# A change to a kernel

A Trainium2 kernel in raw Bass. Each change is traced through the code before it is run; then its result is given, and at the end why.

## The inputs

The reference program's inputs, by name, type and shape:

~~~text
L0_attn_x: float32 [8, 512, 256]
L0_attn_qkv_w: float32 [768, 256]
L0_attn_qkv_b: float32 [768]
L0_attn_w1w: float32 [64, 256]
L0_attn_w2w: float32 [64, 256]
L0_attn_r1w: float32 [64, 256]
L0_attn_r2w: float32 [64, 256]
L0_attn_memv_w: float32 [256, 256]
L0_attn_memv_b: float32 [256]
L0_attn_memg_w: float32 [16, 256]
L0_attn_memg_b: float32 [16]
L0_attn_mem_scale: float32 [16]
L0_attn_iter_mix: float32 []
L0_attn_out_w: float32 [256, 256]
L0_attn_out_b: float32 [256]
L0_attn_decay_logits: float32 [16]
L0_ffn_w1: float32 [4, 256, 1024]
L0_ffn_b1: float32 [4, 1024]
L0_ffn_w2: float32 [4, 1024, 256]
L0_ffn_b2: float32 [4, 256]
L0_ffn_wr: float32 [256, 4]
L0_ffn_br: float32 [4]
~~~

## The kernel

This version passes the check below. Parts that the changes do not touch are left out, as marked.

~~~python
from contextlib import ExitStack
import numpy as np
import concourse.bass as bass
from concourse import mybir
F32, F16, BF16, I32 = mybir.dt.float32, mybir.dt.float16, mybir.dt.bfloat16, mybir.dt.int32
ACT = mybir.ActivationFunctionType
ALU = mybir.AluOpType
AX = mybir.AxisListType
P = 128
B, T, D, H = 8, 512, 256, 16
DH = D // H
KC = D // P
C = T // P
NP2 = H // 2
NL = 6
W_SCALE = 64.0
M_SCALE = 2048.0
SCORE_SCALE = DH ** -0.5 / (W_SCALE * W_SCALE)
NEG = -1.0e30
COL_QK, COL_VM, COL_W1, COL_LN = 0, 512, 1024, 1088
COL_END = 1296
LN_EPS = 1e-5
# ... lines 23 to 25 left out
HC = F // P
ROWS = 256
# ... lines 28 to 30 left out
ROW = D + 4
BLOCKS = N // P
GROUPS = [(0, 8), (8, 16), (16, 24), (24, 28), (28, BLOCKS)]
CHUNK = 1024
RAW_B = range(4, 10)
CHUNKS = 4
def stages_of_a_step():
    shorter = {
# ... lines 39 to 51 stand in the diff
        13: [],
    }
    maxima = {1: 3, 2: 5, 3: 6, 4: 2, 5: 3, 6: 6, 7: 5, 8: 5, 9: 3, 10: 2}
    order, piece, top = [], 0, 0
    for n in range(14):
        scores = [("scores", piece + q) for q in range((4, 4, 2)[n % 3] if n < 12 else 0)]
        piece += len(scores)
        tops = [("maxima", top + q) for q in range(maxima.get(n, 0))]
# ... lines 60 to 64 left out
        lists = [x for x in (scores, tops, shorter[n], values) if x]
# ... lines 66 to 69 left out
    for h in range(H):
        order.insert(order.index(("maxima", h + 22)) + 1, ("flip", h))
# ... lines 72 to 89 stand in the diff
        self.k, self.a, self.b = k, a, b
    def __add__(self, m):
# ... lines 92 to 125 left out
    def stand(self, i):
        if isinstance(i, Count):
            self.eng.nop(nofuse=True)
def attention_and_ffn(nc, x_tok, x_tr, w_proj, qk_bias, v_bias, mem_bias, gate_bias, mem_scale, iter_mix, decay_logits, w_out,
                      out_bias, w_route, b_route, w_1, b_1, w_2, b_2, out):
    ctx = ExitStack()
    with ctx:
        sb = lambda name, shape, dt: ctx.enter_context(nc.sbuf_tensor(name, shape, dt))
        ps = lambda name: ctx.enter_context(nc.psum_tensor(name, [P, 512], F32))
        sem = lambda name: ctx.enter_context(nc.semaphore(name))
# ... lines 136 to 158 left out
        decay_t, at = carve(arena_a, at, (H, 2 * P), F32)
        mv_even, at = carve(arena_a, at, (C, D), F32)
        probs, after_probs = carve(arena_b, 0, (10, T), F32)
        w_stage, _ = carve(arena_b, 0, (KC, COL_END), F32)
        w_hi, at = carve(arena_b, after_probs, (KC, COL_END), F16)
        w_lo, at = carve(arena_b, at, (KC, COL_END), F16)
        x_f, at = carve(arena_b, at, (KC, T), F32)
# ... lines 166 to 169 left out
        qk_parts, at = carve(arena_b, at, (4, 2, T), F16)
        v_aug, at = carve(arena_b, at, (C, H, 32), F32)
        w_ffn, _ = carve(arena_a, 0, (E * CHUNKS * 2 * CHUNK,), F16)
        w_by_expert = w_ffn.rearrange("p (e w) -> p e w", e=E)
        w_raw, _ = carve(arena_a, 2 * 4 * CHUNK, (E * CHUNKS, CHUNK), F32)
# ... lines 175 to 178 left out
        at = 0
# ... lines 180 to 186 left out
        g_32, at = carve(arena_b, at, (4, ROWS), F32)
        base, at = carve(arena_b, at, (E, D), F32)
        c_all, at = carve(arena_b, at, (E, D), F32)
        assert at <= after_raw
        b2_all, at = carve(arena_b, after_raw, (E, D), F32)
        tau, at = carve(arena_b, at, (TABLE,), F32)
        over, at = carve(arena_b, at, (TABLE,), F32)
        in_expert, at = carve(arena_b, at, (TABLE,), F32)
        tokens_of, at = carve(arena_b, at, (TABLE,), F32)
        rows_to, at = carve(arena_b, at, (TABLE,), F32)
        past, at = carve(arena_b, at, (E - 1, TABLE,), F32)
        tab_f, at = carve(arena_b, at, (3, TABLE,), F32)
        tab_i, at = carve(arena_b, at, (2, TABLE,), I32)
        b1_now, at = carve(arena_b, at, (2, HC,), F32)
        gate_now, at = carve(arena_b, at, (2, 2,), F32)
        gate_part, at = carve(arena_b, at, (3, 2,), F32)
        token_now, at = carve(arena_b, at, (2, 2,), I32)
        c_sum, at = carve(arena_b, at, (D,), F32)
        bst_f, at = carve(arena_b, at, (BLOCKS, 6), F32)
        mean_var_f, at = carve(arena_b, at, (BLOCKS, 2), F32)
        rs_f, at = carve(arena_b, at, (4, BLOCKS), F32)
        shift_f, at = carve(arena_b, at, (BLOCKS,), F32)
        n_tok, at = carve(arena_b, at, (E,), I32)
        n_int, at = carve(arena_b, at, (E,), I32)
        starts, at = carve(arena_b, at, (E + 1,), F32)
        assert at <= 59552
        fin, at = carve(arena_a, 0, (BLOCKS, D), F32)
# ... lines 214 to 219 stand in the diff
        v_b = sb("v_b", [P, KC], F32)
        mem_b = sb("mem_b", [P, D], F32)
# ... lines 222 to 224 left out
        out_b = sb("out_b", [P, D], F32)
# ... lines 226 to 239 left out
        res_of = [sb(f"res{n}", [P, C, ROW], F32) for n in range(2)]
# ... lines 241 to 254 left out
        sg = sb("sg", [P, 2, H * C], F32)
# ... lines 256 to 262 stand in the diff
        zs = sb("zs", [P, C, D], F32)
# ... lines 264 to 267 left out
        mean_var = sb("mean_var", [P, C, 2], F32)
        rs = sb("rs", [P, 4, C], F32)
        shift = sb("shift", [P, C], F32)
        h_tab = o_t[0:H, 0:2, :].rearrange("p a t -> p (a t)")[:, 0:P + T]
# ... lines 272 to 292 left out
        sm_ps = [ps(f"sm{n}") for n in range(3)]
        pv_ps = ps("pv")
        y_ps = [pv_ps, sm_ps[2]]
        ms_ps = [ps(f"ms{n}") for n in range(2)]
        flip_ready, flip_done = map(sem, ("flip_ready", "flip_done"))
        small_in, w_in, w_rest_in, const_in, act_const, w_hi_done, dve_const, decay_set, decay_chain, tab_out, tab_in, rows_init = map(sem, (
            "small_in", "w_in", "w_rest_in", "const_in", "act_const", "w_hi_done", "dve_const", "decay_set", "decay_chain", "tab_out", "tab_in", "rows_init"))
        ident_set, masks_set, zeroed, route_set, fill_set, fill_out = map(sem, (
            "ident_set", "masks_set", "zeroed", "route_set", "fill_set", "fill_out"))
        x_in, xhi_done, xlo_done = map(sem, ("x_in", "xhi_done", "xlo_done"))
# ... lines 303 to 310 stand in the diff
            "pool_chain", "dve_chain_n", "dve_chain_m", "dve_chain_t", "dve_chain_o", "dve_chain_g", "dve_chain_s"))
        sq_done, ninv_done, outer_done, cs_ready, cs_read, memarg_done, memexp_done = map(sem, (
            "sq_done", "ninv_done", "outer_done", "cs_ready", "cs_read", "memarg_done", "memexp_done"))
        ot_ready, ot_read, z_done, zt_ready, zt_done, op_ready, y_done = map(sem, (
# ... lines 315 to 320 stand in the diff
            "rank_in", "rank_ready", "rank_read", "gate_arg", "gate_exp", "routed", "scattered", "lg_chain"))
        slot_done, key_const = map(sem, ("slot_done", "key_const"))
        raw_in = [sem(f"raw_in{m}") for m in range(2 * E)]
        whi_done, wlo_done, ffn_const, table_done = map(sem, ("whi_done", "wlo_done", "ffn_const", "table_done"))
        gb_done, gb_hi_done, gb_lo_done, c_ready, c_read, base_done = map(sem, (
            "gb_done", "gb_hi_done", "gb_lo_done", "c_ready", "c_read", "base_done"))
        rows_x_in = [sem(f"rows_x_in{n}") for n in range(2)]
        xt_ready, xt_hi_s, xt_lo_s, row_info, u_ready, gelu_done, ghi_done, hid_done = map(sem, (
            "xt_ready", "xt_hi_s", "xt_lo_s", "row_info", "u_ready", "gelu_done", "ghi_done", "hid_done"))
        y_ready, y_read, yg_done, added, b1_set, f_chain = map(sem, ("y_ready", "y_read", "yg_done", "added", "b1_set", "f_chain"))
        fin_in = [sem(f"fin_in{n}") for n in range(len(GROUPS))]
        fin_stats, fin_chain, fin_done, fin_done_pool, out_s = map(sem, ("fin_stats", "fin_chain", "fin_done", "fin_done_pool", "out_s"))
        N_CONST_IN = 10
        N_ROWS_IN = 10
        JH = NP2 // 2
        N_TAB_IN = 2 + C
        N_TABLES = 2 * (T - 1).bit_length()
        block = ctx.enter_context(nc.Block())
        stages = stages_of_a_step()
# ... lines 340 to 346 stand in the diff
            for stage, n in stages:
                if parts.get(stage, c) and stage in mine:
                    mine[stage](n)
        def schedule(eng, step):
            step(0, 0, True, False, False)
            step(1, 1, True, True, False)
            with eng.Fori(0, (B - 4) // 2) as k:
# ... lines 354 to 373 left out
        def half(t):
            return t // 2 if isinstance(t, int) else Count(t.k, t.a // 2, t.b // 2)
        def u_bank(hc):
            return (st_ps[0], st_ps[1], sm_ps[0], sm_ps[1])[hc % 4]
        maxima_blocks = (((0, 3, 0),), ((1, 3, 0),), ((0, 2, 0), (0, 0, 3 * P)), ((1, 2, 0), (1, 0, 3 * P)), ((0, 1, 0), (1, 1, 2 * P)))
        def later(i, n):
            return (i if isinstance(i, int) else i.b) >= n
# ... lines 381 to 383 left out
        def _(sp):
# ... lines 385 to 454 left out
            def step(i, par, ab, c, t):
# ... lines 456 to 483 left out
                if isinstance(i, int) and i == B:
                    sp.wait_ge(cs_ready, 6 * B)
                    for m in (5, 6):
                        load_weights(m)
                if ab:
                    sp.wait_ge(mrow_done, n_of(2 * i + 2))
                    for p in range(2):
                        sp.dma_start(q_st[par][64 * p + 48:64 * p + 49, :, :].rearrange("o j (c t) -> o (j c) t", t=P), max_row[:, p, :]).then_inc(mrow_in, 16)
                    if before_end(i, 1):
                        rows_from_dram(i + 1, 1 - par, 1)
                if ab:
                    if t:
                        sp.wait_ge(x1_out_s, n_of(16 * (i - 1)))
                        sp.wait_ge(x1t_ready, n_of(4 * (i - 1)))
                        sp.wait_ge(scattered, n_of(128 * (i - 1)))
                        n_of.stand(i)
                    load_residual(i, par)
            sp.wait_ge(xlo_done, 1)
            load_x(1)
            rows_to_dram(0)
            sp.wait_ge(rows_init, 64)
            const_row_of_keys(0)
            for m in range(2):
                rows_from_dram(0, 0, m)
            schedule(sp, step)
            sp.wait_ge(scattered, 128 * B)
            sp.wait_ge(fill_out, 16 * (E + 1))
            sp.wait_ge(table_done, 2)
            def load_rows(t, par):
                first = sp.value_load(tab_i[0:1, 1, bass.ds(value(t), 1)], min_val=0, max_val=E * REGION - ROWS)
# ... lines 514 to 527 left out
            for g, (first, end) in enumerate(GROUPS):
# ... lines 529 to 534 left out
        @block.gpsimd
        def _(pool):
# ... lines 537 to 543 stand in the diff
                pool.wait_ge(xhi_done, n_of(b + 1))
                pool.tensor_tensor(x_lo[par][:, :, 2:], x_f[:, :, :], x_hi[par][:, :, 2:], ALU.subtract).then_inc(xlo_done, 1)
# ... lines 546 to 549 left out
            pool.wait_ge(xlo_done, 1)
# ... lines 551 to 556 stand in the diff
            def powers_of_decays():
                pool.wait_ge(decay_set, 2)
                n, done = 1, 0
                while n < T:
                    m = min(2 * n, T - 1) - n
                    for table, at in ((h_tab, P), (h_rat, 0)):
                        pool.tensor_scalar(table[:, at + n + 1:at + n + m + 1], table[:, at + 1:at + m + 1], table[:, at + n:at + n + 1],
                                           None, ALU.mult).then_inc(decay_chain, 1)
                        done += 1
                    pool.wait_ge(decay_chain, done)
# ... lines 567 to 570 left out
            def later_constants():
# ... lines 572 to 583 left out
                pool.affine_select(out=flip, in_=flip, compare_op=ALU.not_equal, fill=1.0, base=1 - P,
                                   pattern=[[1, P]], channel_multiplier=1).then_inc(route_set, 1)
# ... lines 586 to 588 left out
                pool.affine_select(out=before[:, :], in_=before[:, :], compare_op=ALU.is_ge, fill=0.0, base=-1,
                                   pattern=[[1, P]], channel_multiplier=-1).then_inc(route_set, 1)
                pool.tensor_copy(first_free[:, :], first_slot[:, :]).then_inc(route_set, 1)
                pool.tensor_copy(token[:, :], lane[:, :]).then_inc(route_set, 1)
            def step(i, par, ab, c, t):
                N_LINK = 16
                b = i - 1
                flat = pts[:, :, :, :, :].rearrange("p a h c d -> p (a h c) d")
                nl = 2 * H * C
                p1, p2 = flat[:, 0:nl, :], flat[:, nl:2 * nl, :]
# ... lines 599 to 620 stand in the diff
                        if later(i, 2):
                            pool.wait_ge(memarg_done, n_of(b))
                    if n < 6:
# ... lines 624 to 626 left out
                        pool.tensor_tensor(dst[:, :, at:at + m], two[:, :, first + 1:4],
                                           one[:, :, first:first + 1].broadcast_to([P, nl, m]), ALU.mult).then_inc(pool_chain, 1)
                    elif n == 6:
# ... lines 630 to 637 left out
                def own(n):
# ... lines 639 to 644 left out
                    elif n < 5:
# ... lines 646 to 649 left out
                        pool.tensor_tensor(outer[:, :, n - 1, :].rearrange("p h (a e) -> p h a e", a=NL),
                                           by_line(lines)[:, :, n - 1, :].unsqueeze(3).broadcast_to([P, H, NL, NL]),
                                           by_line(t2)[:, :, n - 1, :].unsqueeze(2).broadcast_to([P, H, NL, NL]), ALU.mult).then_inc(pool_chain, 1)
                    else:
                        dst, source, add = ((C, C - 1, 0), (C + 1, C, 1))[(n - 5) // 2]
                        before_it(8 + n)
                        if n % 2:
                            pool.tensor_tensor(outer[:, :, dst, :], outer[:, :, source, :],
                                               delta[:, :].unsqueeze(2).broadcast_to([P, H, NL * NL]), ALU.mult).then_inc(pool_chain, 1)
# ... lines 659 to 681 stand in the diff
            later_constants()
            schedule(pool, step)
            def tile(t, par, up, down):
                if down:
                    for m in range(2):
                        pool.wait_ge(yg_done, n_of(2 * (t - 1) + m + 1))
                        if m == 0 and later(t, 2):
                            pool.wait_ge(added, n_of(32 * (t - 1)))
                        n_of.stand(t)
                        pool.indirect_dma_start(sums, bass.IndirectOffsetOnAxis(ap=token_now[:, 1 - par, m:m + 1], axis=0),
                                                y_out[1 - par][:, m, :], None, compute_op=ALU.add).then_inc(added, 16)
            pool.wait_ge(x1_out_s, 16 * B)
            ffn_schedule(pool, tile)
            for g, (first, end) in enumerate(GROUPS):
                pool.wait_ge(fin_chain, 14 * (g + 1))
                for n in of_pool(range(first, end)):
                    pool.tensor_scalar(fin[:, n, :], fin[:, n, :], rs_f[:, 1, n:n + 1], shift_f[:, n:n + 1], ALU.mult, ALU.add).then_inc(fin_done_pool, 1)
# ... lines 699 to 704 stand in the diff
            def split_x(a, par):
                act.wait_ge(x_in, n_of(16 * a + 16))
# ... lines 707 to 709 left out
            act.activation(w_hi[:, :, 0:COL_VM], w_stage[:, :, 0:COL_VM], ACT.Copy, scale=W_SCALE).then_inc(w_hi_done, 1)
            def weights(n):
# ... lines 712 to 718 left out
            def queries(a, m):
# ... lines 720 to 723 left out
            def step(i, par, ab, c, t):
                def split_next(_):
# ... lines 726 to 728 left out
                def values_in(n):
# ... lines 730 to 733 left out
                    if n == 0 and later(i, 2):
                        act.wait_ge(pv_done, n_of(12 * b))
                    act.activation(v_aug[:, n, :, 0:DH], ms_ps[0][:, 0:D].rearrange("p (h d) -> p h d", d=DH), ACT.Copy,
                                   scale=1.0 / W_SCALE).then_inc(v_done, 1)
                    act.activation(mv_of[1 - par][:, n, :], ms_ps[0][:, D:2 * D], ACT.Copy, scale=1.0 / W_SCALE).then_inc(mv_done, 1)
                res = res_of[par]
                def normalise(n):
# ... lines 741 to 746 stand in the diff
                def z_rows(n):
# ... lines 748 to 750 left out
                def x1_rows(n):
# ... lines 752 to 754 left out
                def lines_out(n):
# ... lines 756 to 762 left out
                    act.activation(pts[:, :, :, place_of(n), :], bank[:, 0:256].rearrange("p (a h d) -> p a h d", a=4, d=4), ACT.Copy,
                                   scale=1.0 / W_SCALE).then_inc(ln_done, 1)
                def exps(piece):
                    b, g, q = i - 1, piece // 10, piece % 10
                    cls = min(q // 4, 2)
# ... lines 768 to 772 left out
                def o_out(n):
# ... lines 774 to 779 left out
                    act.activation(o_t[:, g, :], pv_ps[:, :], ACT.Copy).then_inc(o_evac, 1)
                def gate_exps(_):
                    act.wait_ge(gate_arg, n_of(i - 1))
                    act.activation(gk[:, 1, :], gk[:, 0, :], ACT.Exp).then_inc(gate_exp, 1)
                def maxima_rows(_):
                    for p in range(2):
                        act.wait_ge(mt_ready, n_of(2 * i + p + 1))
                        if p == 0 and later(i, 1):
                            act.wait_ge(mrow_in, n_of(32 * i))
                        act.activation(max_row[:, p, :], sm_ps[1 + p][0:32, 0:P], ACT.Copy, scale=-1.0 / M_SCALE).then_inc(mrow_done, 1)
# ... lines 790 to 796 stand in the diff
            act.wait_ge(w_rest_in, 16)
            act.activation(w_hi[:, :, COL_VM:], w_stage[:, :, COL_VM:], ACT.Copy, scale=W_SCALE).then_inc(w_hi_done, 1)
            act.wait_ge(dve_const, 3)
            for m in range(4):
# ... lines 801 to 806 stand in the diff
            act.activation(gelu_warm[:, :], gb[:, 0:1], ACT.Gelu)
            def rows_high(t, par):
                act.wait_ge(xt_ready, n_of(t + 1))
                if later(t, 2):
                    act.wait_ge(u_ready, n_of(HC * (t - 1)))
                act.activation(xt_hi[par], ms_ps[0][:, :].rearrange("p (k t) -> p k t", k=KC), ACT.Copy).then_inc(xt_hi_s, 1)
            def tile(t, par, up, down):
                if up:
                    act.wait_ge(b1_set, n_of(t + 1))
                    for hc in range(HC):
# ... lines 817 to 819 left out
                        act.activation(g_32[:, hc % 4, :], u_bank(hc)[:, 0:ROWS], ACT.Gelu, bias=b1_now[:, par, hc:hc + 1],
                                       scale=1.0 / W_SCALE).then_inc(gelu_done, 1)
# ... lines 822 to 830 left out
        def _(pe):
# ... lines 832 to 840 left out
            def step(i, par, ab, c, t):
# ... lines 842 to 859 left out
                def values_in(n):
# ... lines 861 to 863 left out
                def lines_in(n):
# ... lines 865 to 867 left out
                    last = project(out[:, 64:272], 1 - par, COL_LN, 208, 2 + n * P, False)
                    last.then_inc(ln_ready, 1)
                def scores(piece):
                    b, g, q = i - 1, piece // 10, piece % 10
                    ks, qs = k_st[1 - par], q_st[1 - par]
# ... lines 873 to 876 left out
                    if piece >= 2 or later(i, 2):
                        pe.wait_ge(exp_done, n_of(40 * b + piece - 1))
                    out = st_ps[piece % 2]
                    if q < 4:
                        blocks = [(4 * g + q, 0, 0)]
                    elif q < 8:
                        blocks = [(4 * g + q - 4, 1, 0), (4 * g + q - 4, 3, 3 * P)]
                    else:
# ... lines 885 to 896 stand in the diff
                            pe.wait_ge(bias_done, 1)
                    if cls == 0 and (g >= 1 or later(i, 2)):
                        pe.wait_ge(o_evac, n_of(4 * b + g))
                    out = pv_ps
                    for s, at in (((0, 0),), ((1, 0), (3, 3 * P)), ((2, 0),))[cls]:
                        for hl in range(4):
                            slot, col = (hl, 0) if cls == 0 else (4 + hl, at) if cls == 1 else (8 + hl // 2, 2 * P * (hl % 2))
                            width = T - s * P
                            last = pe.matmul(out[32 * hl:32 * hl + 32, s * P:T], v_aug[:, s, 4 * g + hl, :], probs[:, slot, col:col + width],
                                             start=cls == 0, stop=cls == 2, skip_group_check=True)
                    last.then_inc(pv_done, 1)
                def maxima(piece):
                    ks, qs, j = k_st[par], q_st[par], piece // 5
# ... lines 910 to 916 stand in the diff
                    if piece == 20:
                        pe.wait_ge(rows_in[1], n_of(16 * N_ROWS_IN * (i + 1)))
                    if piece >= 3:
# ... lines 920 to 937 stand in the diff
                    if h >= 2:
# ... lines 939 to 945 stand in the diff
                    b = i - 1
# ... lines 947 to 950 left out
                    for hl, h in enumerate(range(3 * q, min(3 * q + 3, H))):
                        pe.matmul(out[:, hl * size:(hl + 1) * size], decay_t[:, h, 0:P], outer[:, h, 0:C, :].rearrange("p c e -> p (c e)"),
                                  start=hl == 0, stop=False, skip_group_check=True)
                        last = pe.matmul(out[:, hl * size:(hl + 1) * size - NL * NL], decay_t[:, h, P:2 * P],
                                         outer[:, h, C - 1:C + 2, :].rearrange("p c e -> p (c e)"), start=False, stop=True, skip_group_check=True)
                    last.then_inc(cs_ready, 1)
                def o_to_tokens(n):
# ... lines 958 to 961 left out
                    for g in range(4):
                        last = pe.transpose(out[:, g * P:(g + 1) * P], o_t[:, g, n * P:(n + 1) * P], ident[:, :])
                    last.then_inc(ot_ready, 1)
                def z_to_rows(n):
# ... lines 966 to 968 left out
                    for kc in range(KC):
                        last = pe.transpose(out[:, kc * P:(kc + 1) * P], zs[:, n, kc * P:(kc + 1) * P], ident[:, :])
# ... lines 971 to 1083 left out
        def _(dve):
# ... lines 1085 to 1112 left out
            def deviation(mean_var, rs, k):
                var, y, h, u = (rs[:, n, :] for n in range(4))
                if k == 0:
                    return dve.tensor_scalar(var, mean_var[:, :, 1], LN_EPS, None, ALU.add)
                if k == 1:
                    return dve.tensor_scalar(h.bitcast(I32), var.bitcast(I32), 1, None, ALU.arith_shift_right)
                if k == 2:
                    return dve.tensor_scalar(y.bitcast(I32), h.bitcast(I32), -1.0, RSQRT_SEED, ALU.mult, ALU.add)
                if k == 3:
                    return dve.tensor_scalar(var, var, -0.5, None, ALU.mult)
                if k % 3 == 1:
                    return dve.tensor_tensor(u, y, y, ALU.mult)
                if k % 3 == 2:
                    return dve.tensor_tensor(h, u, var, ALU.mult)
                return dve.scalar_tensor_tensor(y, h, 1.5, y, ALU.add, ALU.mult)
            def weights(n):
# ... lines 1129 to 1132 left out
            def queries(a, m):
                dve.wait_ge(qk_hi, n_of(4 * a + m + 1))
                dve.scalar_tensor_tensor(qk_parts[:, m, 1, :], ms_ps[m % 2][:, :], qk_b[:, m:m + 1], qk_parts[:, m, 0, :],
# ... lines 1136 to 1142 stand in the diff
                    ins.then_inc(dve_chain_t, 1)
                def t_wait():
# ... lines 1145 to 1152 stand in the diff
                    b = i - 2
                    if part == 0:
                        for n in range(C):
                            dve.wait_ge(y_done, n_of(4 * b + n + 1))
                            t_chain(dve.bn_stats(bst[:, n, :], res[:, n, 0:D]))
                        for n in range(C):
                            dve.wait_ge(dve_chain_t, n_of(NT * b + n + 1))
# ... lines 1160 to 1169 stand in the diff
                NR = 19
                rl = [0]
                def r_chain(ins):
                    rl[0] += 1
                    ins.then_inc(lg_chain, 1)
                def r_wait():
                    dve.wait_ge(lg_chain, n_of(NR * (i - 2) + rl[0]))
                def choose(_):
# ... lines 1178 to 1203 left out
                def place_rows(_):
# ... lines 1205 to 1217 left out
                    dve.tensor_tensor(res[:, :, D + 2], gk[:, 0, :], res[:, :, D + 1], ALU.subtract)
                    dve.wait_ge(rank_read, n_of(2 * b + 2))
                    r_chain(dve.tensor_tensor(picked[:, :, :, :], chosen[:, :, :, :], slot_f[:, :, :].unsqueeze(1).broadcast_to([P, 2, C, E]), ALU.mult))
                    r_wait()
                    dve.tensor_reduce(slot_k[:, :, :], picked[:, :, :, :], AX.X, ALU.add).then_inc(slot_done, 1)
                    dve.wait_ge(slot_done, n_of(b + 1))
                    dve.tensor_copy(slot_i[:, par, :, :], slot_k[:, :, :]).then_inc(routed, 1)
# ... lines 1225 to 1243 stand in the diff
                    dve.wait_ge(sq_done, n_of(b + 1))
                    if not later(i, 2):
                        dve.wait_ge(tab_in, 16 * N_TAB_IN)
                    dve.tensor_reduce(n2[:, :, :].rearrange("p a l -> p (a l)"), t1[:, :, :, :].rearrange("p a l d -> p (a l) d"), AX.X, ALU.add).then_inc(dve_chain_n, 1)
# ... lines 1248 to 1260 left out
                def memory(q):
# ... lines 1262 to 1300 left out
                def o_out(n):
# ... lines 1302 to 1306 left out
                    dve.tensor_tensor(zs[:, n, :].rearrange("p (h d) -> p h d", d=DH), ot[:, :, 0:DH],
                                      rec[:, n, :].unsqueeze(2).broadcast_to([P, H, DH]), ALU.mult).then_inc(ot_read, 1)
                def z(n):
# ... lines 1310 to 1316 stand in the diff
                    b, links = i - 2, [0]
# ... lines 1318 to 1325 left out
                    g_link(dve.tensor_reduce(gated[:, :], sg2[:, 0, :].rearrange("p (h c) -> p c h", c=C), AX.X, ALU.add))
# ... lines 1327 to 1333 stand in the diff
                queries(0, m)
            dve.wait_ge(gb_hi_done, 1)
            dve.tensor_tensor(gb_lo[:, :], gb[:, :], gb_hi[:, :], ALU.subtract).then_inc(gb_lo_done, 1)
            dve.wait_ge(bias_ready, 1)
            dve.tensor_tensor(out_b[:, :], out_b[:, :], pv_ps[:, 0:D], ALU.add).then_inc(bias_done, 1)
# ... lines 1339 to 1525 left out
~~~

## The check

Each version is built for the chip and then run in the instruction-level simulator with its race detector on. The run must end, and the outputs must be finite and agree with the reference within bounds. A version can fail by a data race, a semaphore race, a deadlock, NaN or inf, wrong values, a read of memory that it has not written, or a refusal by the build. The simulator fills memory that was never written with NaN and refuses most reads of bytes that still belong to an earlier tile.

## Change 1, to the kernel above

~~~diff
--- before.py
+++ after.py
@@ -39,13 +39,13 @@
         0: [("o_tokens", 0), ("o_tokens", 1), ("o_tokens", 2), ("memory_scores", 0), ("o_tokens", 3), ("values_in", 0)],
         1: [("memory_gates", 0), ("values_in", 1), ("lines_in", 0), ("values_in", 2), ("lines_in", 1), ("values_in", 3), ("z", 0), ("z", 1), ("lines_in", 2)],
         2: [("z", 2), ("lines_in", 3), ("z", 3), ("weights", 6), ("weights", 7), ("split", 0), ("z_rows", 0), ("z_rows", 1), ("z_rows", 2)],
-        3: [("z_rows", 3), ("weights", 8), ("projection", 0), ("projection", 1), ("weights", 9), ("projection", 2), ("projection", 3), ("nothing", 0), ("layernorm", 0), ("weights", 10)],
-        4: [("queries", 0), ("layernorm", 1), ("queries", 1), ("layernorm", 2), ("norms", 0), ("queries", 2), ("layernorm", 3)],
-        5: [("layernorm", 4), ("queries", 3), ("layernorm", 5), ("layernorm", 6), ("layernorm", 7), ("weights", 11), ("weights", 12), ("nothing", 1)],
-        6: [("first_weights", 0), ("normalise", 0), ("normalise", 1), ("normalise", 2), ("x1_rows", 0), ("x1_rows", 1), ("first_weights", 1), ("normalise", 3)],
-        7: [("x1_rows", 2), ("x1_rows", 3), ("first_weights", 2), ("weights", 13)],
-        8: [("logits", 0), ("memory", 0), ("memory", 1), ("first_weights", 3)],
-        9: [("gates", 0), ("rank", 0), ("weights", 14), ("weights", 15), ("nothing", 2), ("nothing", 3), ("memory", 2), ("memory", 3)],
+        3: [("z_rows", 3), ("weights", 8), ("projection", 0), ("projection", 1), ("weights", 9), ("projection", 2), ("projection", 3), ("nothing", 0), ("layernorm", 0), ("layernorm", 1), ("weights", 10)],
+        4: [("queries", 0), ("seed", 0), ("queries", 1), ("layernorm", 2), ("norms", 0), ("queries", 2), ("layernorm", 3)],
+        5: [("normalise", 0), ("queries", 3), ("normalise", 1), ("normalise", 2), ("x1_rows", 0), ("normalise", 3), ("x1_rows", 1), ("weights", 11), ("weights", 12), ("nothing", 1)],
+        6: [("first_weights", 0), ("x1_rows", 2), ("x1_rows", 3), ("first_weights", 1), ("logits", 0)],
+        7: [("first_weights", 2), ("gates", 0), ("weights", 13)],
+        8: [("rank", 0), ("memory", 0), ("memory", 1), ("first_weights", 3)],
+        9: [("weights", 14), ("weights", 15), ("nothing", 2), ("nothing", 3), ("memory", 2), ("memory", 3)],
         10: [("first_weights", 4), ("memory", 4), ("first_weights", 5), ("maxima_rows", 0)],
         11: [("memory", 5)],
         12: [("last_memory_scores", 0)],
@@ -72,18 +72,17 @@
     def after(stage, *more):
         at = order.index(stage) + 1
         order[at:at] = more
-    for n in range(12):
-        last = (4, 8, 10)[n % 3] + 10 * (n // 3) - 1
-        after(("scores", last), ("mask", n))
     after(("lines_in", 3), ("exterior", 0), ("exterior", 1))
     for n in range(2, 9):
         after(("scores", 8 + n), ("exterior", n))
-    after(("mask", 4), ("own", 0))
+    after(("scores", 17), ("own", 0))
     for n in range(1, 9):
         after(("scores", 18 + n), ("own", n))
-    after(("mask", 9), ("value_bias", 0))
-    after(("mask", 10), ("row_bias", 0))
-    after(("mask", 11), *(("scatter", n) for n in range(2 * C)))
+    for n in range(C):
+        after(("scores", 27 + n), ("value_bias", n))
+        after(("scores", 36 + n), ("row_bias", n))
+    for n in range(2 * C):
+        after(("scores", 32 + n), ("scatter", n))
     return order
 class Count:
     def __init__(self, k, a, b):
@@ -214,6 +213,7 @@
         ident = sb("ident", [P, P], F32)
         ident_b = sb("ident_b", [P, P], BF16)
         mask_st = sb("mask_st", [P, P], BF16)
+        mask_ts = sb("mask_ts", [P, T], F32)
         before = sb("before", [P, P], BF16)
         ones_b = sb("ones_b", [P, P], BF16)
         qk_b = sb("qk_b", [P, 4], F32)
@@ -256,7 +256,7 @@
         sg2 = sb("sg2", [P, 2, H * C], F32)
         gate_raw = sb("gate_raw", [P, C, H], F32)
         gated = sb("gated", [P, C], F32)
-        maxes_of_blocks = sb("maxes_of_blocks", [P, NP2, 5, C], F32)
+        junk = sb("junk", [P, 3, T], BF16)
         maxes = sb("maxes", [P, 64], F32)
         max_row = sb("max_row", [32, 2, P], F16)
         rec = sb("rec", [P, C, H], F32)
@@ -303,8 +303,8 @@
         qk_ready, qk_hi, qk_lo = map(sem, ("qk_ready", "qk_hi", "qk_lo"))
         rows_in = [sem(f"rows_in{m}") for m in range(2)]
         rows_out = [sem(f"rows_out{m}") for m in range(4)]
-        sm_ready, mt_ready, sm_read, maxes_done, mrow_done, mrow_in = map(sem, ("sm_ready", "mt_ready", "sm_read", "maxes_done", "mrow_done", "mrow_in"))
-        st_ready, exp_done, masked, pv_done, o_evac = map(sem, ("st_ready", "exp_done", "masked", "pv_done", "o_evac"))
+        sm_ready, mt_ready, sm_read, mrow_done, mrow_in = map(sem, ("sm_ready", "mt_ready", "sm_read", "mrow_done", "mrow_in"))
+        st_ready, exp_done, pv_done, o_evac = map(sem, ("st_ready", "exp_done", "pv_done", "o_evac"))
         vm_ready, v_done, mv_done, ln_ready, ln_done = map(sem, (
             "vm_ready", "v_done", "mv_done", "ln_ready", "ln_done"))
         pool_chain, dve_chain_n, dve_chain_m, dve_chain_t, dve_chain_o, dve_chain_g, dve_chain_s = map(sem, (
@@ -315,6 +315,7 @@
             "ot_ready", "ot_read", "z_done", "zt_ready", "zt_done", "op_ready", "y_done"))
         res_in = [sem(f"res_in{n}") for n in range(2)]
         bias_ready, bias_done, mvb_done, norm_ready = map(sem, ("bias_ready", "bias_done", "mvb_done", "norm_ready"))
+        var_done, seed_log, seed_done = map(sem, ("var_done", "seed_log", "seed_done"))
         res_done, x1_done, x1_out_s, x1t_ready, x1t_done, lg_ready, lg_done = map(sem, (
             "res_done", "x1_done", "x1_out_s", "x1t_ready", "x1t_done", "lg_ready", "lg_done"))
         rank_in, rank_ready, rank_read, gate_arg, gate_exp, routed, scattered, lg_chain = map(sem, (
@@ -340,7 +341,7 @@
         def run(mine, i, ab, c, t):
             at = i if isinstance(i, int) else None
             parts = {"maxima": ab, "maxima_rows": ab, "queries": ab and at != B - 1, "split": ab and at != B - 1, "flip": at == 0, "first_weights": at == B, "weights": at == B + 1, "nothing": at == B + 1}
-            for stage in ("o_tokens", "memory_gates", "z", "z_rows", "projection", "layernorm", "normalise", "x1_rows", "logits", "gates", "rank"):
+            for stage in ("o_tokens", "memory_gates", "z", "z_rows", "projection", "layernorm", "seed", "normalise", "x1_rows", "logits", "gates", "rank"):
                 parts[stage] = t
             parts["scatter"] = t
             parts["memory_scores"], parts["last_memory_scores"] = t and at != B + 1, at == B
@@ -537,7 +538,8 @@
             n_of = Counter(pool)
             pool.memset(ident[:, :], 0.0).then_inc(pool_chain, 1)
             pool.memset(mask_st[:, :], 0.0).then_inc(pool_chain, 1)
-            pool.wait_ge(pool_chain, 2)
+            pool.memset(mask_ts[:, :], 0.0).then_inc(pool_chain, 1)
+            pool.wait_ge(pool_chain, 3)
             pool.affine_select(out=ident[:, :], in_=ident[:, :], compare_op=ALU.not_equal, fill=1.0, base=0,
                                pattern=[[-1, P]], channel_multiplier=1).then_inc(ident_set, 1)
             def split_x(b, par):
@@ -551,6 +553,8 @@
             pool.memset(q_st[1][32:33, :, :], M_SCALE).then_inc(zeroed, 1)
             pool.wait_ge(zeroed, 3)
             pool.memset(k_st[0][:, :, :, :].bitcast(F32), 0.0).then_inc(zeroed, 1)
+            pool.affine_select(out=mask_ts[:, T - P:T], in_=mask_ts[:, T - P:T], compare_op=ALU.is_ge, fill=NEG, base=0,
+                               pattern=[[-1, P]], channel_multiplier=1).then_inc(masks_set, 1)
             pool.affine_select(out=mask_st[:, :], in_=mask_st[:, :], compare_op=ALU.is_ge, fill=NEG, base=0,
                                pattern=[[1, P]], channel_multiplier=-1).then_inc(masks_set, 1)
             pool.memset(k_st[1][:, :, :, :].bitcast(F32), 0.0).then_inc(zeroed, 1)
@@ -599,22 +603,10 @@
                 ta, tb, ln = (v[:, :, :, :].rearrange("p a l d -> p (a l) d") for v in (t1, t2, lines))
                 by_line = lambda v: v[:, 0, :, :].rearrange("p (h c) a -> p h c a", c=C)
                 def before_it(n):
-                    pool.wait_ge(pool_chain, n_of(N_LINK * b + (2 + n)))
+                    pool.wait_ge(pool_chain, n_of(N_LINK * b + (3 + n)))
                 def split_next(_):
                     if later(i, 1):
                         split_x(i + 1, 1 - par)
-                def mask(n):
-                    g, cls = n // 3, n % 3
-                    pool.wait_ge(exp_done, n_of(40 * b + 10 * g + (4, 8, 10)[cls]))
-                    n_of.stand(i)
-                    if cls < 2:
-                        diagonals = [probs[:, 4 * cls:4 * cls + 4, at:at + P] for at in ((0,), (0, 3 * P))[cls]]
-                    else:
-                        diagonals = [probs[:, 8:10, :].rearrange("p q (m t) -> p (q m) t", m=2)[:, :, 0:P]]
-                    for diagonal in diagonals:
-                        last = pool.affine_select(out=diagonal, in_=diagonal, compare_op=ALU.is_ge, fill=0.0, base=0,
-                                                  pattern=[[0, 4], [1, P]], channel_multiplier=-1)
-                    last.then_inc(masked, 1)
                 def exterior(n):
                     if n == 0:
                         pool.wait_ge(ln_done, n_of(4 * b + 4))
@@ -659,23 +651,25 @@
                         else:
                             pool.tensor_tensor(outer[:, :, dst, :], outer[:, :, dst, :], outer[:, :, add, :],
                                                ALU.add).then_inc(pool_chain if n == 6 else outer_done, 1)
-                def value_bias(_):
-                    pool.wait_ge(mv_done, n_of(4 * b + 4))
+                def value_bias(n):
+                    if n == 0:
+                        pool.wait_ge(mv_done, n_of(4 * b + 4))
                     mv = mv_of[1 - par]
-                    pool.tensor_tensor(mv[:, :, :], mv[:, :, :], mem_b[:, :].unsqueeze(1).broadcast_to([P, C, D]), ALU.add).then_inc(mvb_done, 1)
-                def row_bias(_):
-                    if not later(i, 2):
-                        pool.wait_ge(bias_done, 1)
-                    pool.wait_ge(res_in[1 - par], n_of(16 * half(b) + 16))
+                    pool.tensor_tensor(mv[:, n, :], mv[:, n, :], mem_b[:, :], ALU.add).then_inc(mvb_done, 1)
+                def row_bias(n):
+                    if n == 0:
+                        if not later(i, 2):
+                            pool.wait_ge(bias_done, 1)
+                        pool.wait_ge(res_in[1 - par], n_of(16 * half(b) + 16))
                     res = res_of[1 - par]
-                    pool.tensor_tensor(res[:, :, 0:D], res[:, :, 0:D], out_b[:, :].unsqueeze(1).broadcast_to([P, C, D]), ALU.add).then_inc(res_done, 1)
+                    pool.tensor_tensor(res[:, n, 0:D], res[:, n, 0:D], out_b[:, :], ALU.add).then_inc(res_done, 1)
                 def scatter(n):
                     if n == 0:
                         pool.wait_ge(routed, n_of(i - 1))
                         n_of.stand(i)
                     pool.indirect_dma_start(slots, bass.IndirectOffsetOnAxis(ap=slot_i[:, par, n // C, n % C:n % C + 1], axis=0),
                                             res_of[par][:, n % C, :], None).then_inc(scattered, 16)
-                run({"split": split_next, "mask": mask, "exterior": exterior, "own": own, "value_bias": value_bias, "row_bias": row_bias,
+                run({"split": split_next, "exterior": exterior, "own": own, "value_bias": value_bias, "row_bias": row_bias,
                      "scatter": scatter}, i, ab, c, t)
             powers_of_decays()
             split_x(1, 1)
@@ -699,6 +693,7 @@
         @block.scalar
         def _(act):
             n_of = Counter(act)
+            act.preload_act_table_set("natural_log_exp_and_others")
             act.wait_ge(small_in, 32)
             act.activation(h_tmp[:, 1:2], h_tmp[:, 0:1], ACT.Exp, scale=-1.0).then_inc(act_const, 1)
             act.activation(alpha[:, 1:2], alpha[:, 0:1], ACT.Exp, scale=-1.0).then_inc(act_const, 1)
@@ -741,6 +736,11 @@
                     if n == 0:
                         act.wait_ge(norm_ready, n_of(i - 1))
                     act.activation(res[:, n, 0:D], res[:, n, 0:D], ACT.Identity, bias=shift[:, n:n + 1], scale=rs[:, 1, n:n + 1]).then_inc(x1_done, 1)
+                def seed(_):
+                    act.wait_ge(var_done, n_of(i - 1))
+                    act.activation(rs[:, 2, :], rs[:, 0, :], ACT.Ln).then_inc(seed_log, 1)
+                    act.wait_ge(seed_log, n_of(i - 1))
+                    act.activation(rs[:, 1, :], rs[:, 2, :], ACT.Exp, scale=-0.5).then_inc(seed_done, 1)
                 def flip_out(h):
                     act.wait_ge(flip_ready, h + 1)
                     act.activation(decay_t[:, h, :], st_ps[h % 2][:, 0:2 * P], ACT.Copy).then_inc(flip_done, 1)
@@ -790,7 +790,7 @@
                 def memory_gates(_):
                     act.wait_ge(memarg_done, n_of(i - 1))
                     act.activation(sg2[:, :, :], sg[:, :, :], ACT.Exp, scale=-1.0).then_inc(memexp_done, 1)
-                run({"first_weights": weights, "weights": weights, "split": split_next, "values_in": values_in, "normalise": normalise,
+                run({"first_weights": weights, "weights": weights, "split": split_next, "values_in": values_in, "seed": seed, "normalise": normalise,
                      "queries": lambda m: queries(i + 1, m), "flip": flip_out, "z_rows": z_rows, "x1_rows": x1_rows, "lines_in": lines_out,
                      "scores": exps, "values": o_out, "gates": gate_exps, "maxima_rows": maxima_rows,
                      "memory_gates": memory_gates}, i, ab, c, t)
@@ -801,6 +801,7 @@
                 queries(0, m)
             act.wait_ge(const_in, 16 * N_CONST_IN)
             act.activation(gb[:, :], b1_all[:, :, :].rearrange("p e c -> p (e c)"), ACT.Gelu).then_inc(gb_done, 1)
+            act.preload_act_table_set("natural_log_exp_and_others")
             act.wait_ge(gb_done, 1)
             act.activation(gb_hi[:, :], gb[:, :], ACT.Copy).then_inc(gb_hi_done, 1)
             schedule(act, step)
@@ -885,12 +886,17 @@
                         blocks = [(4 * g + 2 * q - 16, 2, 0), (4 * g + 2 * q - 15, 2, 2 * P)]
                     for m, (h, s, at) in enumerate(blocks):
                         width = T - s * P
-                        last = pe.matmul(out[:, at:at + width], ks[:, h % 2, h // 2, s * P:(s + 1) * P], qs[:, h // 2, s * P:T],
-                                         start=m == 0, stop=True, skip_group_check=True)
-                    last.then_inc(st_ready, 1)
+                        pe.matmul(out[:, at:at + width], ks[:, h % 2, h // 2, s * P:(s + 1) * P], qs[:, h // 2, s * P:T],
+                                  start=m == 0, stop=False, skip_group_check=True)
+                    if q < 4:
+                        pe.matmul(out[:, 0:P], ident_b[:, :], mask_st[:, :], start=False, stop=True, skip_group_check=True).then_inc(st_ready, 1)
+                    else:
+                        both = out[:, :].rearrange("p (m t) -> p m t", t=P)[:, 0:4:3 if q < 8 else 2, :]
+                        pe.matmul(both, ident_b[:, :], mask_st[:, :].unsqueeze(1).broadcast_to([P, 2, P]),
+                                  start=False, stop=True, skip_group_check=True).then_inc(st_ready, 1)
                 def values(n):
                     b, g, cls = i - 1, n // 3, n % 3
-                    pe.wait_ge(masked, n_of(12 * b + n + 1))
+                    pe.wait_ge(exp_done, n_of(40 * b + 10 * g + (4, 8, 10)[cls]))
                     if n == 0:
                         pe.wait_ge(v_done, n_of(4 * b + 4))
                         if not later(i, 2):
@@ -910,7 +916,7 @@
                     if piece == 0:
                         pe.wait_ge(rows_in[0], n_of(16 * N_ROWS_IN * (i + 1)))
                         if not later(i, 1):
-                            pe.wait_ge(masks_set, 1)
+                            pe.wait_ge(masks_set, 2)
                             pe.wait_ge(dve_const, 2)
                         if not later(i, 2):
                             pe.wait_ge(key_const, 32 * i + 32)
@@ -920,18 +926,11 @@
                         pe.wait_ge(sm_read, n_of(40 * i + piece - 2))
                     elif piece and later(i, 1):
                         pe.wait_ge(mrow_done, n_of(2 * i - 2 + piece))
-                    out = sm_ps[piece % 3]
                     for m, (p, tile, at) in enumerate(maxima_blocks[piece % 5]):
                         width = (tile + 1) * P
-                        pe.matmul(out[:, at:at + width], qs[:, j, tile * P:(tile + 1) * P], ks[:, p, j, 0:width],
-                                  start=m == 0, stop=False, skip_group_check=True)
-                    if piece % 5 < 2:
-                        pe.matmul(out[:, 3 * P:4 * P], mask_st[:, :], ident_b[:, :], start=False, stop=True, skip_group_check=True).then_inc(sm_ready, 1)
-                    else:
-                        both = out[:, 2 * P:4 * P].rearrange("p (m s) -> p m s", m=2) if piece % 5 < 4 else \
-                            out[:, :].rearrange("p (m n s) -> p m n s", m=2, n=2)[:, :, 1, :]
-                        pe.matmul(both, mask_st[:, :], ident_b[:, :].unsqueeze(1).broadcast_to([P, 2, P]),
-                                  start=False, stop=True, skip_group_check=True).then_inc(sm_ready, 1)
+                        last = pe.matmul(sm_ps[piece % 3][:, at:at + width], qs[:, j, tile * P:(tile + 1) * P], ks[:, p, j, 0:width],
+                                         start=m == 0, stop=True, skip_group_check=True)
+                    last.then_inc(sm_ready, 1)
                 def flip_decays(h):
                     pe.wait_ge(tab_in, 16 * N_TAB_IN)
                     pe.wait_ge(route_set, 21)
@@ -939,7 +938,7 @@
                         pe.wait_ge(flip_done, h - 1)
                     pe.matmul(st_ps[h % 2][:, 0:2 * P], flip, decay_t[:, h, :], start=True, stop=True).then_inc(flip_ready, 1)
                 def maxima_to_rows(_):
-                    pe.wait_ge(maxes_done, n_of(4 * i + 4))
+                    pe.wait_ge(sm_read, n_of(40 * i + 40))
                     for p in range(2):
                         pe.transpose(sm_ps[1 + p][0:32, 0:P], maxes[:, 32 * p:32 * p + 32], ident[:, :]).then_inc(mt_ready, 1)
                 def memory(q):
@@ -1136,7 +1135,7 @@
                                          ALU.add, ALU.subtract).then_inc(qk_lo, 1)
             def step(i, par, ab, c, t):
                 res = res_of[par]
-                NT = 2 * C + 4 + 9
+                NT = 2 * C + 3
                 tl = [0]
                 def t_chain(ins):
                     tl[0] += 1
@@ -1145,8 +1144,7 @@
                     dve.wait_ge(dve_chain_t, n_of(NT * (i - 2) + tl[0]))
                 def residual(n):
                     b = i - 2
-                    if n == 0:
-                        dve.wait_ge(res_done, n_of(b + 1))
+                    dve.wait_ge(res_done, n_of(4 * b + n + 1))
                     dve.wait_ge(op_ready, n_of(4 * b + n + 1))
                     dve.tensor_tensor(res[:, n, 0:D], ms_ps[n % 2][:, 0:D], res[:, n, 0:D], ALU.add).then_inc(y_done, 1)
                 def layernorm_1(part):
@@ -1160,10 +1158,18 @@
                             n_of.stand(b)
                             t_chain(dve.bn_aggr(mean_var[:, n, :], bst[:, n, :]))
                         return
-                    for k in range(2 * part - 2, min(2 * part, 13)):
+                    var, y, h, u = (rs[:, n, :] for n in range(4))
+                    if part == 1:
                         t_wait()
-                        t_chain(deviation(mean_var, rs, k))
-                    if part == 7:
+                        dve.tensor_scalar(var, mean_var[:, :, 1], LN_EPS, None, ALU.add).then_inc(var_done, 1)
+                    elif part == 2:
+                        dve.wait_ge(seed_done, n_of(i - 1))
+                        t_chain(dve.tensor_tensor(u, y, y, ALU.mult))
+                        t_wait()
+                        t_chain(dve.scalar_tensor_tensor(h, u, -0.5, var, ALU.mult, ALU.mult))
+                    else:
+                        t_wait()
+                        t_chain(dve.scalar_tensor_tensor(y, h, 1.5, y, ALU.add, ALU.mult))
                         t_wait()
                         assert tl[0] == NT
                         dve.scalar_tensor_tensor(shift[:, :], mean_var[:, :, 0], -1.0, rs[:, 1, :], ALU.mult, ALU.mult).then_inc(norm_ready, 1)
@@ -1225,19 +1231,13 @@
                     assert rl[0] == NR, rl
                 def maxima(piece):
                     dve.wait_ge(sm_ready, n_of(40 * i + piece + 1))
-                    dve.tensor_reduce(maxes_of_blocks[:, piece // 5, piece % 5, :], sm_ps[piece % 3][:, :].rearrange("p (m s) -> p m s", s=P),
-                                      AX.X, ALU.max).then_inc(sm_read, 1)
-                def maxima_of_rows(_):
-                    dve.wait_ge(sm_read, n_of(40 * i + 40))
-                    if later(i, 1):
-                        dve.wait_ge(mt_ready, n_of(2 * i))
-                    by_tile = maxes[:, :].rearrange("p (a j n) -> p a j n", a=2, n=C)
-                    by_piece = maxes_of_blocks[:, :, :, :].rearrange("p j q m -> p q j m")
-                    halves = maxes_of_blocks[:, :, 4, :].rearrange("p j (a m) -> p a j m", a=2)
-                    dve.tensor_reduce(by_tile[:, :, :, 3], by_piece[:, 0:2, :, :], AX.X, ALU.max).then_inc(maxes_done, 1)
-                    dve.tensor_reduce(by_tile[:, :, :, 2], by_piece[:, 2:4, :, 0:3], AX.X, ALU.max).then_inc(maxes_done, 1)
-                    dve.tensor_reduce(by_tile[:, :, :, 1], halves, AX.X, ALU.max).then_inc(maxes_done, 1)
-                    dve.tensor_copy(by_tile[:, :, :, 0], by_piece[:, 2:4, :, 3]).then_inc(maxes_done, 1)
+                    n_of.stand(i)
+                    for m, (p, tile, at) in enumerate(maxima_blocks[piece % 5]):
+                        width = (tile + 1) * P
+                        col = 32 * p + 4 * (piece // 5) + tile
+                        last = dve.tensor_tensor_reduce(junk[:, piece % 3, at:at + width], sm_ps[piece % 3][:, at:at + width], mask_ts[:, T - width:T],
+                                                        1.0, NEG, ALU.add, ALU.max, maxes[:, col:col + 1])
+                    last.then_inc(sm_read, 1)
                 def norms(_):
                     b = i - 1
                     NN = 3
@@ -1310,7 +1310,7 @@
                     b = i - 2
                     if n == 0:
                         dve.wait_ge(dve_chain_g, n_of(NG * (b + 1)))
-                        dve.wait_ge(mvb_done, n_of(b + 1))
+                        dve.wait_ge(mvb_done, n_of(4 * b + 4))
                     dve.wait_ge(ot_read, n_of(4 * b + n + 1))
                     dve.scalar_tensor_tensor(zs[:, n, :], mv_of[par][:, n, :], gated[:, place_of(n):place_of(n) + 1], zs[:, n, :], ALU.mult, ALU.add).then_inc(z_done, 1)
                 def gates(_):
@@ -1327,7 +1327,7 @@
                     g_link(dve.tensor_scalar(gated[:, :], gated[:, :], 1.0 / H, None, ALU.mult))
                     assert links[0] == NG
                 run({"first_weights": weights, "weights": weights, "queries": lambda m: queries(i + 1, m), "projection": residual,
-                     "layernorm": layernorm_1, "logits": choose, "rank": place_rows, "norms": norms, "maxima": maxima, "maxima_rows": maxima_of_rows, "memory": memory,
+                     "layernorm": layernorm_1, "logits": choose, "rank": place_rows, "norms": norms, "maxima": maxima, "memory": memory,
                      "memory_scores": lambda _: memory_scores(i - 2), "memory_gates": gates,
                      "last_memory_scores": lambda _: memory_scores(i - 1), "o_tokens": o_out, "z": z}, i, ab, c, t)
             for m in range(4):
~~~

### Trace

Step 1. Inventory, in diff order.
- Stage table: `layernorm` shrinks from parts 0..7 to 0..3, `seed` is new, and `normalise`, `x1_rows`, `logits`, `gates` and `rank` move earlier.
- Order: `mask` goes; `own`, `value_bias`, `row_bias` and `scatter` hang on `scores`, the last three in parts.
- SBUF: `mask_ts` [128,512] F32 is added, and `junk` [128,3,512] BF16 replaces `maxes_of_blocks`.
- Semaphores: `masked` and `maxes_done` go; `var_done`, `seed_log` and `seed_done` come.
- `run` gives `seed` the condition `t`.
- Pool: third memset, `pool_chain` base 3, a second `masks_set` increment, no `mask`, four-part biases.
- ACT: two table preloads and `seed`.
- PE: the causal mask moves from the maxima banks to the score banks; `values` waits `exp_done`; `masks_set` becomes 2; `maxima_to_rows` waits `sm_read`.
- DVE: `NT` 11, shorter layernorm, `tensor_tensor_reduce` maxima, new counts on `res_done` and `mvb_done`.

Step 2. Do the anchors exist, and in what order? Stages 0..11 hold 4,4,2 scores repeated, so 40 pieces, 0..39. `own` 0 follows piece 17 and `own` 1..8 follow 19..26. `value_bias` takes 27..30, `row_bias` 36..39, `scatter` 32..39. At piece 36 the later insertion puts `scatter` 4 ahead of `row_bias` 0. They use `res_of[par]` and `res_of[1 - par]`, so distinct buffers. `scatter` 0 waits `routed` at `i-1`, raised in DVE's `rank` in stage 8, while piece 32 lies in stage 9. Eight scatters still give 128 per step, as SP's `128 * (i - 1)` expects.

Step 3. Pool start. `mask_ts` is zeroed, `pool.wait_ge(pool_chain, 3)` follows, and then its last 128 columns are selected. Thus the select does not overtake the memset. The initial total is three, and `before_it` uses `3 + n`, so the per-step count of 16 is shifted by exactly the extra memset. Any wait on this semaphore in the omitted lines cannot be checked.

Step 4. Is the score mask the right triangle? The output has keys on partitions and queries along columns. `mask_st` keeps `col - partition >= 0` and puts NEG where query < key. `ident_b` as stationary passes it through untransposed: correct. For q<4 the single block is diagonal at column 0. For q=4..7 the blocks start at 0 and 3P, and `[0:4:3]` picks columns 0 and 384. For q=8,9 they start at 0 and 2P, and step 2 picks 0 and 256. Each matches.

Step 5. PSUM bits. The first block has start=True and clears the bank. The second, start=False, finds clear bits and overwrites. The mask product then finds set bits and adds, which is the rule on the Trainium skill's page "PSUM — Partial Sum Buffer". NEG times SCORE_SCALE (0.25/4096) is about -6e25, whose exp is 0, the same value that the removed `fill=0.0` wrote. NEG is finite in BF16, and its products with the identity's zeros are zero, so no NaN. The two-block broadcast moving operand is a form the old maxima code issued.

Step 6. Does `values` start too early? It waits `exp_done` at 40b+10g+4, 8 or 10, the very threshold Pool's mask had. At b=0, g=0: 4, 8, 10; at g=3: 34, 38, 40. Scores are issued two banks ahead and their exps precede in ACT order, so dropping Pool from the loop adds no cycle.

Step 7. Maxima mask. Here queries are partitions and keys columns. `mask_ts` keeps partition >= column in its last 128 columns, and `mask_ts[:, T - width:T]` ends on the diagonal tile. For tile 3, width is 512; for tile 0, width 128 takes just the triangle. Correct at both ends.

Step 8. Columns and operands. `col = 32*p + 4*(piece//5) + tile` equals the old "(a j n)" layout. Piece 0 gives 3, piece 2 gives 2 and 0, piece 39 gives 29 and 61. Every column is filled: per j, five pieces supply 3,3,(2,0),(2,0),(1,1), eight columns. The instruction has one PSUM input and one SBUF input, legal on VectorE; the accumulator is F32 and max is not a narrowing sum. `junk` reaches at most 512 elements.

Step 9. Who orders DVE's reads and writes? `mask_ts`: PE's piece 0 of step 0 waits `masks_set` 2, and DVE waits on `sm_ready` after it. `junk` slot reuse at piece p+3: PE waits `sm_read` 40i+p+1 before the matmul that DVE then waits for. Across steps, piece 39 and piece 0 share slot 0, and `maxima_to_rows` waited 40i+40 in between.

Step 10. The removed `mt_ready` wait guarded `maxes`. Could piece 0 of step i write column 3 while the transpose of step i-1 reads it? DVE waits `sm_ready` 40i+1, an increment on a PE matmul behind both transposes. The TensorE page says that matmuls start and complete in program order, so the read is over. Pieces 1 and 2 wait `mrow_done` as well.

Step 11. Transposes now wait `sm_read` 40i+40. Two instructions per piece share one increment on the last; it is the later one on a strict FIFO engine, so all 64 columns are written. Banks sm1 and sm2 are also free by then.

Step 12. Layernorm count. Part 0 gives 4+4=8; part 1 waits 8 and raises `var_done`; part 2 adds u (9) and h (10) with a wait between; part 3 adds y (11) and waits. `NT` = 2*4+3 = 11, so the assertion holds. Algebra: h = -0.5*u*var, y = (h+1.5)*y, one Newton step on exp(-0.5 ln var). That is a good seed.

Step 13. Races on `rs`. ACT writes row 2, waits `seed_log`, writes row 1, raises `seed_done`; DVE waits it before u and before overwriting row 2. At i=2 all counts are 1; at a middle step i they are i-1. The next ACT write of row 1 follows its own `norm_ready` wait of the step before.

Step 14. Cross-engine order of `seed`. DVE: layernorm 0, 1, queries 0, 1, layernorm 2. ACT: queries 0, seed, queries 1. ACT's seed needs layernorm 1, already ahead; DVE's queries 1 needs ACT past seed. No ring. `normalise` 0 needs layernorm 3 at the end of stage 4, also ahead.

Step 15. Bias counts. `res_done` rises four per step from i=1, and residual n of b=i-2 waits 4b+n+1; `z` waits 4b+4 on `mvb_done`. Both parts agree.

Step 16. Moved PE stages. `x1_rows` still follows queries 3 and precedes `logits`. `rank`, however, passes ahead of `memory` 0 and 1. Its bank and its waits are in omitted lines, as are `memory`'s; if they name each other's reads, the move would hurt. The printed lines show `rank_read` at 2b+2 after `choose`, which holds.

Step 17. Space grows by 2048+3072-640 = 4480 bytes per partition; the total cannot be formed. The preloads name a set that has both exp and ln; the second follows the Gelu that would evict it.

Step 18. Weighing. No printed line yields a fault. The riskiest new access is DVE's write to `maxes` without `mt_ready`, closed by `last.then_inc(sm_ready, 1)` behind the transposes on PE. The remaining doubt is `rank` before `memory` on unseen banks, which could be a hang or a race. The forecast is a pass.

Verdict before the run: it passes the check (chance of passing: 73 in 100).

### Result

The version failed with a semaphore race.

~~~text
SemaphoreRace: Pool (I-976) increments semaphore 189:scattered from 128 to 144 and is not ordered after SP (I-339)'s wait for it >= 128, which can be met by Pool (I-891) (incremented it to 16), Pool (I-894) (incremented it to 32), Pool (I-897) (incremented it to 48), Pool (I-900) (incremented it to 64), Pool (I-903) (incremented it to 80), Pool (I-910) (incremented it to 96), Pool (I-914) (incremented it to 112), Pool (I-918) (incremented it to 128) and also by Pool (I-894) (incremented it to 32), Pool (I-897) (incremented it to 48), Pool (I-900) (incremented it to 64), Pool (I-903) (incremented it to 80), Pool (I-910) (incremented it to 96), Pool (I-914) (incremented it to 112), Pool (I-918) (incremented it to 128) and this update: on hardware the wait may pass after either.
~~~

## Trying a fix

SP (I-339) waits `scattered` >= 128 in step i=2, before `load_residual(2, 0)`. Pool's I-891 to I-918 are that step's eight scatters; I-976, 128 to 144, is `scatter` 0 of i=3. DMAs on one queue need not complete in order, so I-976 could stand in for I-891. It must follow SP's wait or the counted completions. Formerly `row_bias`, after `mask` 10, waited `res_in[1 - par]`, raised by that load, before `scatter` after `mask` 11. The change puts `row_bias` 0 at piece 36, behind `scatter` 0..4 at 32..36. `routed` does not replace the link: its `res_done` chain reaches only load i-2. Anchoring `row_bias` at 31 + n restores it at every step with both stages, without a further wait.

~~~diff
--- before.py
+++ after.py
@@ -81,5 +81,5 @@
     for n in range(C):
         after(("scores", 27 + n), ("value_bias", n))
-        after(("scores", 36 + n), ("row_bias", n))
+        after(("scores", 31 + n), ("row_bias", n))
     for n in range(2 * C):
         after(("scores", 32 + n), ("scatter", n))
~~~

`row_bias` 0 now waits for load i-1 before `scatter` 0, and SP issued that load after its `scattered` wait. That load needs only scatters through step i-1, so no cycle appears. At i=B+1 there is no `row_bias`, but SP's last wait inside a step was at B-1 and is already covered. Counts and space stay the same. The remaining risk is a second fault, in left-out lines that relied on the removed `masked` link or around the moved `rank`. Chance of passing: 77 in 100.

The patched version passed the check.

The run confirms that placing `row_bias` 0 ahead of `scatter` 0 removes the report, and that no second fault lay behind it in the simulator; the patched version was not run on a chip. The patch cures the fault by restoring an existing link. It gives up the late slots 36..39 of `row_bias`: Pool now meets the `res_in` wait at the place after score 31, ahead of `scatter` 0. That `load_residual` raises `res_in`, and which steps run `row_bias`, rests on left-out lines; the patched run agrees with both.

## Why change 1 failed

The rule is on the Trainium skill's DMA page: a DMA's 16 increments land independently, and two DMAs in flight on one semaphore can fill each other's count. What protected these lines was the old order, in which Pool met the `res_in` wait before any scatter. A chip is exposed too: a step 2 scatter may still read `res_of[0]` when the load refills it. That needs one DMA engine's share of a step 2 scatter to be so late that other engines' increments from I-976 complete the count of 128 (not run).

The trace in hindsight. Step 2 stopped short. It found that "at piece 36 the later insertion puts `scatter` 4 ahead of `row_bias` 0" and closed on "distinct buffers", having otherwise checked for `scatter` only the `routed` wait and that eight scatters total 128. It assumed that the move shed no ordering and that a matching total makes a shared count safe.

Reading the removed anchors, mask 10 and mask 11, together with SP's `sp.wait_ge(scattered, n_of(128 * (i - 1)))`, which precedes `load_residual(i, par)`, would have shown the lost link at i=2 and 3.

Step 11 is inexact: two of every five maxima pieces have one block and so one instruction, not two; its conclusion about the last increment still holds.

Step 18's "No printed line yields a fault" is false, since the lost link can be read from the printed lines. It named `maxes` as the riskiest access and did not weigh `scattered`. Its leftover doubt, `rank` ahead of `memory`, remains in the patched version, since the repair does not touch that order; the simulator reported nothing there.

To carry over. When DMA issues that share a completion semaphore move ahead of another stage, check whether a wait in that stage was what kept the next batch's increments behind the consumer's wait for the previous batch, or behind all the completions which that wait counts; matching totals and separate buffers do not show it.
